# A change to a kernel

A Trainium2 kernel in raw Bass. Each change is traced through the code before it is run; then its result is given, and at the end why.

## The inputs

The reference program's inputs, by name, type and shape:

~~~text
x: float32 [16, 224, 512]
ctx_1024: float32 [16, 750, 512]
L0_attn_wq: float32 [512, 512]
L0_attn_aq: float32 [16, 512]
L0_attn_bq: float32 [512, 16]
L0_attn_wk: float32 [512, 512]
L0_attn_ak: float32 [16, 512]
L0_attn_bk: float32 [512, 16]
L0_attn_wv: float32 [512, 512]
L0_attn_av: float32 [16, 512]
L0_attn_bv: float32 [512, 16]
L0_attn_wo: float32 [512, 512]
L0_attn_ao: float32 [16, 512]
L0_attn_bo: float32 [512, 16]
L0_xattn_sa_wq: float32 [512, 512]
L0_xattn_sa_bq: float32 [512]
L0_xattn_sa_wk: float32 [512, 512]
L0_xattn_sa_bk: float32 [512]
L0_xattn_sa_wv: float32 [512, 512]
L0_xattn_sa_bv: float32 [512]
L0_xattn_ln1_g: float32 [512]
L0_xattn_ln1_b: float32 [512]
L0_xattn_ca_wq: float32 [512, 512]
L0_xattn_ca_bq: float32 [512]
L0_xattn_ca_wk: float32 [512, 512]
L0_xattn_ca_bk: float32 [512]
L0_xattn_ca_wv: float32 [512, 512]
L0_xattn_ca_bv: float32 [512]
L0_xattn_ln2_g: float32 [512]
L0_xattn_ln2_b: float32 [512]
L0_xattn_fc1_w: float32 [512, 2048]
L0_xattn_fc1_b: float32 [2048]
L0_xattn_fc2_w: float32 [2048, 512]
L0_xattn_fc2_b: float32 [512]
L0_xattn_ln3_g: float32 [512]
L0_xattn_ln3_b: float32 [512]
L0_ffn_w1: float32 [2048, 512]
L0_ffn_b1: float32 [2048]
L0_ffn_w2: float32 [512, 2048]
L0_ffn_b2: float32 [512]
~~~

## The kernel

This version passes the check below. Parts that the changes do not touch are left out, as marked.

~~~python
from contextlib import ExitStack
import math
import concourse.bass as bass
from concourse import mybir
ALU = mybir.AluOpType
ACT = mybir.ActivationFunctionType
AX = mybir.AxisListType
F32 = mybir.dt.float32
F16 = mybir.dt.float16
BF16 = mybir.dt.bfloat16
P = 128
D = 512
DC = D // P
T = 224
HD = 32
GH = P // HD
G = D // P
TILES = (0, T - P)
S_ACT = 16.0
S_W = 256.0
UNSPLIT = 1.0 / (S_ACT * S_W)
RESPLIT = S_ACT * UNSPLIT
S_QK = S_ACT * S_ACT
ROOT = math.sqrt(HD)
EXP_SCALE = 1.0 / (S_QK * ROOT)
LIFT = math.log(4096.0) * ROOT
MASK_LHS, MASK_RHS = 1024.0, -60000.0
EPS = 1e-5
MAGIC = 1.5 * 2.0 ** 23
VW = 2 * HD + 1
ST_RING = 3
FF = 2048
class Semaphores(ExitStack):
    def __init__(self):
        super().__init__()
        self.handles = []
    def enter_context(self, context):
        self.handles.append(super().enter_context(context))
        return self.handles[-1]
class Batch:
    def __init__(self, first, i=None, turns=1):
        self.first, self.i, self.turns = first, i, turns
        self.par = first % 2
    def __add__(self, n):
        return Batch(self.first + n, self.i, self.turns)
    def exists(self, total):
        return self.i is not None or 0 <= self.first < total
    def val(self, f):
        v = f(self.first)
        if self.i is None:
            return v
        step = f(self.first + 2) - v
        assert all(f(self.first + 2 * t) == v + step * t for t in range(self.turns)) and v >= 0, (v, step)
        return self.i * step + v if step else v
    def number(self):
        return self.first if self.i is None else self.i * 2 + self.first
def wait(eng, sem, value):
    if not isinstance(value, int) or value > 0:
        eng.wait_ge(sem, value)
def wait_apart(eng, sem, value, passed):
    wait(eng, sem, value)
    if not isinstance(value, int):
        eng.sem_inc(passed, 1)
# ... lines 64 to 76 left out
class WeightSplit:
    def __init__(self, nc, sems, st, tag, pieces, loras, ring, ps=None):
        def sem(name):
            return sems.enter_context(nc.semaphore(f"{tag}_{name}"))
        self.pieces, self.loras, self.ring, self.ps = pieces, loras, ring, ps
        self.w_loaded = [sem(f"w_loaded{n}") for n in range(ring)]
        self.ab_loaded, self.w_hi_done, self.w_lo_done = sem("ab_loaded"), sem("w_hi_done"), sem("w_lo_done")
        self.lora_full, self.merged = sem("lora_full"), sem("merged")
        self.n_lora = sum(x is not None for x in loras)
        self.stage = st.enter_context(nc.sbuf_tensor(f"{tag}_stage", [P, ring, 4, 512], F32))
        if self.n_lora:
            self.ab = st.enter_context(nc.sbuf_tensor(f"{tag}_ab", [16, self.n_lora, 2, 512], F32))
    def sync(self, sp):
        for n, lora in enumerate(self.loras):
            if lora is not None:
                for k in range(2):
                    sp.dma_start(self.ab[:, n, k, :], lora[k]).then_inc(self.ab_loaded, 16)
        for n, (src, _, _) in enumerate(self.pieces):
            if n >= self.ring:
                sp.wait_ge(self.w_lo_done, n - self.ring + 1)
            sp.dma_start(self.stage[:, n % self.ring], src).then_inc(self.w_loaded[n % self.ring], 16)
    def tensor(self, pe):
        for n in range(self.n_lora):
            if n == 0:
                pe.wait_ge(self.ab_loaded, 32 * self.n_lora)
            else:
                pe.wait_ge(self.merged, n)
            for c in range(4):
                last = pe.matmul(self.ps[:, c, :], self.ab[:, n, 0, c * P:(c + 1) * P], self.ab[:, n, 1, :],
                                 start=True, stop=True)
            last.then_inc(self.lora_full, 1)
        pe.wait_ge(self.w_lo_done, len(self.pieces))
    def scalar(self, act):
        for n, (_, hi, _) in enumerate(self.pieces):
            if self.loras[n] is not None:
                act.wait_ge(self.merged, n + 1)
            else:
                act.wait_ge(self.w_loaded[n % self.ring], 16 * (n // self.ring + 1))
            act.mul(hi, self.stage[:, n % self.ring], S_W).then_inc(self.w_hi_done, 1)
    def vector(self, dve):
        for n, (_, hi, lo) in enumerate(self.pieces):
            stage = self.stage[:, n % self.ring]
            dve.wait_ge(self.w_loaded[n % self.ring], 16 * (n // self.ring + 1))
            if self.loras[n] is not None:
                dve.wait_ge(self.lora_full, n + 1)
                dve.scalar_tensor_tensor(stage, self.ps[:, :, :], 1.0 / 16, stage,
                                         ALU.mult, ALU.add).then_inc(self.merged, 1)
                dve.wait_ge(self.merged, n + 1)
            dve.wait_ge(self.w_hi_done, n + 1)
            dve.scalar_tensor_tensor(lo, stage, S_W, hi, ALU.mult, ALU.subtract).then_inc(self.w_lo_done, 1)
def attention(nc, sems, tag, x_in, kv_in, x_out, w, loras, biases, norm, causal, full_slots):
    NB = x_in.shape[0]
    cross = kv_in is not None
    has_wo = len(w) == 4
    KT = kv_in.shape[1] if cross else T
    NCH = 6 if cross else 2
    KC = KT // NCH
    QTILES = (2 if cross else 1) * GH
    PAIRS = NCH // 2 * GH
    HALF = PAIRS // 2
    split_slots = [s for s in range(2) if s not in full_slots]
    N_SPLIT, N_FULL = len(split_slots), len(full_slots)
    O_WIDTH = [HD + 1 if s in full_slots else VW for s in range(2)]
    O_AT = [0, O_WIDTH[0]]
    OW = sum(O_WIDTH)
    st = ExitStack()
    def sb(name, shape, dt):
        return st.enter_context(nc.sbuf_tensor(f"{tag}_{name}", shape, dt))
    def sem(name):
        return sems.enter_context(nc.semaphore(f"{tag}_{name}"))
    with st:
        w_hi = sb("w_hi", [P, DC, 512 * len(w)], F16)
        w_lo = sb("w_lo", [P, DC, 512 * len(w)], F16)
        ps_all = st.enter_context(nc.psum_tensor(f"{tag}_ps", [P, 8, 512], F32))
# ... lines 151 to 166 left out
        vf = sb("vf", [KC, G, NCH, 2 * N_FULL, HD + 1], F32) if N_FULL else None
# ... lines 168 to 198 left out
        spill = nc.dram_tensor(f"{tag}_spill", [2, P, 2 * T + 2 * KT], F16).ap()
# ... lines 200 to 205 left out
        proj_full, proj_hi, proj_free = sem("proj_full"), sem("proj_hi"), sem("proj_free")
# ... lines 207 to 217 left out
        IN_JOBS = ({0: ["x0", "x1"], 1: ["c0", "c1"], 2: ["c2", "c3"], 3: ["c4", "c5"]} if cross
                   else {2: ["x0", "x1"]})
        UNIT_JOBS = ["q", "k0", "k1", "v0", "v1"] if cross else ["qk", "v0"]
        HALVED = ["k0", "k1", "v0"] if cross else []
        LAST_K = "k1" if cross else "qk"
        STACK_DMAS = 5
        LAST_V = "v1" if cross else "v0"
        OUT_JOBS = {1: ["ot0", "ot1"], 2: ["y0", "y1"]} if has_wo else {}
        UNSPLIT_JOBS = ["y0", "y1", "row"]
        ALL_JOBS = [k for d in (IN_JOBS, OUT_JOBS) for ks_ in d.values() for k in ks_] + UNIT_JOBS + ["row"]
        AHEAD = 2 if cross else 1
        NORM_STEP = 3 if has_wo else 1
        STORE_STEP = 1 if has_wo else 3
        def prologue():
            def inputs(b):
                for g in sorted(IN_JOBS):
                    for kind in IN_JOBS[g]:
                        yield kind, Batch(b), 0, 0
            def loads(b):
                yield "load", Batch(b), 0, 0
                for n in range(3 if cross else 0):
                    yield "load c", Batch(b), 0, n
# ... lines 240 to 243 left out
            def unit(g):
                for kind in UNIT_JOBS:
                    if kind in HALVED:
                        yield kind, Batch(0), g, "first half"
                    yield kind, Batch(0), g, 0
                yield "spill", Batch(0), g, 0
                yield "stack", Batch(0), g, 0
# ... lines 251 to 327 left out
        def epilogue():
            yield "evacuate", Batch(NB - 1), G - 1, 1
            for g in sorted(OUT_JOBS):
                for kind in OUT_JOBS[g]:
                    yield kind, Batch(NB - 1), 0, 0
            if has_wo:
                yield "store", Batch(NB - 2), 0, 0
            yield "norm", Batch(NB - 1), 0, 0
            yield "apply", Batch(NB - 1), 0, 0
            yield "store", Batch(NB - 1), 0, 0
# ... lines 338 to 343 left out
        for kind, b, g, n in whole:
# ... lines 345 to 348 left out
        def run(eng, perform):
            for event in prologue():
                perform(*event)
            def body(b):
                for g in range(G):
                    for event in step(b, g):
                        perform(*event)
            over_batches(eng, NB, body)
            for event in epilogue():
                perform(*event)
        def job_no(kind, b, g):
            return b.val(lambda k: job_index[kind, k, g]), job_index[kind, b.first, g] % 2
        def no(b, g, per_unit, n):
            return b.val(lambda k: (G * k + g) * per_unit + n)
        def slot(n):
            return n % HALF % 2
        def head(n):
            return n // HALF + 2 * slot(n)
        def chunk(n):
            return n % HALF // 2 * 2
        def p_buffer(n):
            return n % 4 if N_SPLIT != 1 else n % 4 // 2
        def split_no(g, n):
            return (g * PAIRS + n) // (2 // N_SPLIT) + 1
        def probabilities_ready(b, g, n):
            if slot(n) in full_slots:
                return exp_done, no(b, g, PAIRS, n + 1)
            return lo_done, b.val(lambda k: G * k * PAIRS * N_SPLIT // 2 + split_no(g, n))
        def st_bank(g, n):
            m = g * PAIRS + n
            return 1 if not cross and m == G * PAIRS - 1 else m % ST_RING
        def st_free(b, g, n):
            m = g * PAIRS + n
            back = next(d for d in range(1, G * PAIRS) if st_bank(0, (m - d) % (G * PAIRS)) == st_bank(g, n))
            if m < back and b.i is None and b.first == 0:
                return exp_done, 0
            past = m - back
            return probabilities_ready(b + (past // (G * PAIRS)), past // PAIRS % G, past % PAIRS)
        def done_before(b, g, per_unit, n, ring):
            return b.val(lambda k: max((G * k + g) * per_unit + n - ring + 1, 0))
        def inputs_split(k):
            return job_index[kv_name, k, 0] if cross or k < 2 else job_index[LAST_V, k - 1, 3]
        def stack_count(b, g, own):
            return b.val(lambda k: 16 * STACK_DMAS * ((G * k + g) // 2 + own))
        def destination(kind, b, g, part):
# ... lines 394 to 414 left out
            return vs[:, g, c0:c1, :, cols] if N_SPLIT else None, KC, (c1 - c0) * P, dict(c=c1 - c0, h=GH)
        def slot_heads(values, slots):
            return values[:, :, 2 * slots[0]:2 * slots[-1] + 2, :]
        def source(kind, b, g, bank):
            _, parts, n, dims = destination(kind, b, g, 0)
            ps = ps_proj[0:parts, bank, 0:n]
            if dims is None:
                return ps
            if "h" in dims:
                return ps.rearrange("p (c h t) -> p c h t", **dims)
            return ps.rearrange("p (c t) -> p c t", **dims)
        def job_scale(kind):
            return S_ACT if kind[0] in "xco" else RESPLIT
        block = st.enter_context(nc.Block())
        @block.sync
        def _(sp):
            if biases is not None:
                sp.dma_start(b_row[:, :], biases[:, 0:2 * D]).then_inc(bias_in, 16)
            def perform(kind, b, g, part):
# ... lines 434 to 454 left out
                elif kind == "residual":
                    if has_wo:
                        wait_apart(sp, proj_free, b.val(lambda k: job_index["y1", k - 2, 0] + 1 if k >= 2 else 0),
                                   passed)
                    else:
# ... lines 460 to 463 left out
                elif kind == "spill":
                    wait_apart(sp, proj_free, b.val(lambda k: job_index[LAST_K, k, g] + 1), passed)
                    wait(sp, stacked[g % 2], stack_count(b, g, 0))
                    sp.dma_start(spill[g % 2], proj[:, g % 2, :]).then_inc(spilled[g % 2], 16)
                elif kind == "stack":
                    sp.wait_ge(spilled[g % 2], b.val(lambda k: 16 * ((G * k + g) // 2 + 1)))
                    heads = spill[g % 2].rearrange("(h d) n -> d h n", d=HD)
                    sp.dma_start(qk_stack[0:HD, g], heads[:, :, T:2 * T + KT]).then_inc(stacked[g % 2], 16)
                    for r, q_at in ((HD, T), (2 * HD, 0)):
                        sp.dma_start(qs[r:r + HD, g], heads[:, :, q_at:q_at + T]).then_inc(stacked[g % 2], 16)
                        sp.dma_start(ks[r:r + HD, g], heads[:, :, 2 * T + KT:]).then_inc(stacked[g % 2], 16)
                elif kind == "row":
                    wait(sp, proj_free, b.val(lambda k: job_index[kind, k, g] + 1))
                    sp.dma_start(qs[96:97, g, :, :], mrow[:, g % 2, :]).then_inc(mrow_in[g % 2], 16)
                elif kind == "store":
# ... lines 479 to 487 left out
        def _(pe):
            pe.wait_ge(const_pool, 1)
            pe.wait_ge(const_dve, 1)
            def transposes(bank, n, tiles):
                for rows, chunks, at in tiles:
                    for c in range(chunks):
                        k = rows.shape[0]
                        last = pe.transpose(ps_proj[:, bank, c * n + at:c * n + at + k],
                                            rows[:, c * P:(c + 1) * P], ident[0:k, 0:k])
                return last
            def split_product(out, left, right, first=True, halves=(0, 1)):
                for c in range(DC):
                    if c // (DC // 2) in halves:
                        for n, (i, j) in enumerate(((0, 0), (0, 1), (1, 0))):
                            mm = pe.matmul(out, left(i, c), right(j, c), start=first and c == 0 and n == 0,
                                           stop=c == DC - 1 and n == 2)
                return mm
            def perform(kind, b, g, n):
# ... lines 506 to 510 left out
                elif kind in ALL_JOBS:
                    job, bank = job_no(kind, b, g)
                    halves = (0, 1) if kind not in HALVED else (0,) if n == "first half" else (1,)
                    if 0 in halves:
                        wait(pe, proj_free, b.val(lambda k: max(job_index[kind, k, g] - 1, 0)))
                    w_part = (w_hi, w_lo)
                    if kind in ("x0", "x1"):
# ... lines 518 to 535 left out
                    elif kind in ("y0", "y1"):
                        pe.wait_ge(proj_free, b.val(lambda k: job_index["ot1", k, 0] + 1))
                        q0 = TILES[int(kind[1])]
                        last = split_product(ps_proj[:, bank, :], lambda i, c: ot[:, i, c, q0:q0 + P],
                                             lambda j, c: w_part[j][:, c, 3 * D:4 * D])
                    else:
                        pe.wait_ge(proj_free, b.val(lambda k: inputs_split(k) + 1))
                        if kind[0] == "v":
                            c0, c1 = (0, min(4, NCH)) if kind == "v0" else (4, NCH)
# ... lines 545 to 567 left out
                elif kind == "max":
# ... lines 569 to 577 left out
                    else:
                        wait(pe, max_done, done_before(b, g, QTILES, n, 2))
                        for t in range(2):
# ... lines 581 to 585 left out
                            last = pe.matmul(ps_qk[:, n % 2, t * T + k0:t * T + k1],
                                             qs[0:96, g, n, TILES[t]:TILES[t] + P], ks[0:96, g, n, k0:k1],
                                             start=not first, stop=not causal or first)
                            if causal and not first:
                                last = pe.matmul(ps_qk[:, n % 2, t * T + TILES[t]:t * T + T], mask_eye[:, :],
                                                 mask_q[:, t, TILES[t]:T], start=False, stop=True)
                    last.then_inc(qk_full, 1)
                elif kind == "scores":
# ... lines 594 to 596 left out
                    bank = st_bank(g, n)
                    h, c0 = head(n), chunk(n)
                    for c in (c0, c0 + 1):
                        first = causal and c > 0
                        q0, at = (c * KC if causal else 0), (c - c0) * T
                        if first:
                            pe.matmul(ps_st[0:KC, bank, at:at + T], mask_eye[0:KC, 0:KC], mask_k[:, c, :],
                                      start=True, stop=False)
                        last = pe.matmul(ps_st[0:KC, bank, at + q0:at + T], ks[:, g, h, c * KC:(c + 1) * KC],
                                         qs[:, g, h, q0:T], start=not first, stop=not causal or first)
                        if causal and not first:
                            last = pe.matmul(ps_st[0:KC, bank, at:at + KC], mask_eye[0:KC, 0:KC],
                                             mask_k[:, c, 0:KC], start=False, stop=True)
                    last.then_inc(st_full, 1)
                elif kind == "values":
                    if n % HALF == 0:
                        wait(pe, pv_evac, no(b, g, 2, n // HALF))
                    if n == 0:
                        pe.wait_ge(proj_free, b.val(lambda k: job_index[LAST_V, k, g] + 1))
                    pe.wait_ge(*probabilities_ready(b, g, n))
                    s, c0, buf = slot(n), chunk(n), p_buffer(n)
                    for c in (c0, c0 + 1):
                        for t, q0 in enumerate(TILES):
                            at = (c - c0) * T + q0
                            first = n % HALF == 0 and c == 0 and t == 0
                            final = n % HALF == HALF - 1 and c == NCH - 1 and t == 1
                            if s in full_slots:
                                last = pe.matmul(ps_pv[:, t, O_AT[s]:O_AT[s] + HD + 1], p_full[:, buf, at:at + P],
                                                 vf[:, g, c, 2 * full_slots.index(s) + n // HALF, :],
                                                 start=first, stop=final)
                                continue
                            both = [(p_hi[:, buf, at:at + P], VW), (p_lo[:, buf, at:at + P], HD + 1)]
                            for k, (left, cols) in enumerate(both if c == 0 else both[::-1]):
                                last = pe.matmul(ps_pv[:, t, O_AT[s]:O_AT[s] + cols], left,
                                                 vs[:, g, c, 2 * split_slots.index(s) + n // HALF, 0:cols],
                                                 start=first and k == 0, stop=final and k == 1)
                    last.then_inc(pv_done, 1)
            run(pe, perform)
        @block.scalar
        def _(act):
            act.wait_ge(const_dve, 1)
            def perform(kind, b, g, n):
                if n == "first half":
                    return
                if kind == "weights":
                    weights.scalar(act)
                elif kind in ALL_JOBS and kind not in UNSPLIT_JOBS:
                    job, bank = job_no(kind, b, g)
                    if kind in ("q", "qk"):
                        wait(act, spilled[g % 2], b.val(lambda k: 16 * ((G * k + g) // 2)))
                    act.wait_ge(proj_full, b.val(lambda k: job_index[kind, k, g] + 1))
                    out, src = destination(kind, b, g, 0)[0], source(kind, b, g, bank)
                    if kind[0] == "v":
                        if N_FULL:
                            c0, c1 = (0, min(4, NCH)) if kind == "v0" else (4, NCH)
                            last = act.mul(vf[:, g, c0:c1, :, 0:HD], slot_heads(src, full_slots), RESPLIT)
                        if N_SPLIT:
                            last = act.mul(out, slot_heads(src, split_slots), RESPLIT)
                        last.then_inc(proj_hi, 1)
                    else:
                        act.mul(out, src, job_scale(kind)).then_inc(proj_hi, 1)
                elif kind == "scores":
                    act.wait_ge(st_full, no(b, g, PAIRS, n + 1))
                    wait(act, pv_done, done_before(b, g, PAIRS, n, 4))
                    scores = ps_st[0:KC, st_bank(g, n), 0:2 * T]
                    if slot(n) in full_slots:
                        act.activation(p_full[:, p_buffer(n), :], scores, ACT.Exp, scale=EXP_SCALE
                                       ).then_inc(exp_done, 1)
                    else:
                        act.activation(p_hi[:, p_buffer(n), :], scores, ACT.Exp, scale=EXP_SCALE)
                        act.activation(scores, scores, ACT.Exp, scale=EXP_SCALE).then_inc(exp_done, 1)
                elif kind == "evacuate":
                    act.wait_ge(pv_done, no(b, g, PAIRS, HALF * (n + 1)))
                    if n == 0:
                        wait(act, o_done, done_before(b, g, 1, 0, 2))
                        wait(act, rden_done, done_before(b, g, 1, 0, 2))
                    act.copy(o_raw[:, g % 2, :, OW * n:OW * (n + 1)], ps_pv).then_inc(pv_evac, 1)
            run(act, perform)
        @block.vector
        def _(dve):
            if N_SPLIT:
                dve.memset(vs[:, :, :, :, HD:HD + 1], S_ACT)
            if N_FULL:
                dve.memset(vf[:, :, :, :, HD:HD + 1], S_ACT)
            dve.memset(ks[96:97, :, :, :], S_QK).then_inc(const_dve, 1)
            if biases is not None:
                dve.wait_ge(bias_in, 16)
                dve.tensor_scalar(b_pair[0:1, :], b_row[:, :], S_W, None, ALU.mult).then_inc(b_split, 1)
                dve.wait_ge(b_split, 1)
                dve.scalar_tensor_tensor(b_lo[:, :], b_row[:, :], S_W, b_pair[0:1, :], ALU.mult,
                                         ALU.subtract).then_inc(b_split, 1)
                dve.memset(ones[:, :], S_ACT).then_inc(b_split, 1)
            def perform(kind, b, g, n):
                if n == "first half":
                    return
                if kind == "weights":
                    weights.vector(dve)
                elif kind in ALL_JOBS:
                    job, bank = job_no(kind, b, g)
                    if kind[0] == "y":
                        t = int(kind[1])
                        dve.wait_ge(proj_full, b.val(lambda k: job_index[kind, k, g] + 1))
                        if t == 0:
                            wait(dve, yn_done, b.val(lambda k: 2 * k))
                            dve.wait_ge(x_res_in[b.par], b.val(lambda k: 32 * (k // 2 + 1)))
                        last = dve.scalar_tensor_tensor(z[:, t, :], ps_proj[:, bank, :], UNSPLIT,
                                                        x_res[:, b.par, t, :], ALU.mult, ALU.add)
                        last.then_inc(proj_free, 1)
                    elif kind == "row":
                        dve.wait_ge(proj_full, b.val(lambda k: job_index[kind, k, g] + 1))
                        wait(dve, mrow_in[g % 2], b.val(lambda k: 16 * ((G * k + g) // 2)))
                        dve.tensor_scalar(mrow[:, g % 2, :], ps_proj[0:GH, bank, 0:T], -1.0 / S_QK, LIFT,
                                          ALU.mult, ALU.add).then_inc(proj_free, 1)
                    elif kind[0] == "v" and not N_SPLIT:
                        dve.wait_ge(proj_hi, b.val(lambda k: hi_index[kind, k, g] + 1))
                        dve.sem_inc(proj_free, 1)
                    else:
                        dve.wait_ge(proj_hi, b.val(lambda k: hi_index[kind, k, g] + 1))
                        src = source(kind, b, g, bank)
                        if kind[0] == "v":
                            src = slot_heads(src, split_slots)
                        dve.scalar_tensor_tensor(destination(kind, b, g, 1)[0], src,
                                                 job_scale(kind), destination(kind, b, g, 0)[0],
                                                 ALU.mult, ALU.subtract).then_inc(proj_free, 1)
                elif kind == "max":
                    dve.wait_ge(qk_full, no(b, g, QTILES, n + 1))
                    if cross:
                        h, t = n // 2, n % 2
                        dve.tensor_reduce(mx[:, g, t, h:h + 1], ps_qk[:, :, 0:KT // 2], AX.XY, ALU.max
                                          ).then_inc(max_done, 1)
                    else:
                        dve.tensor_reduce(mx[:, g, :, n], ps_qk[:, n % 2, 0:2 * T].rearrange("p (t k) -> p t k", t=2),
                                          AX.X, ALU.max).then_inc(max_done, 1)
                elif kind == "scores" and slot(n) in split_slots:
                    dve.wait_ge(exp_done, no(b, g, PAIRS, n + 1))
                    buf = p_buffer(n)
                    dve.tensor_tensor(p_lo[:, buf, :], ps_st[0:KC, st_bank(g, n), 0:2 * T], p_hi[:, buf, :],
                                      ALU.subtract).then_inc(lo_done, 1)
                elif kind == "evacuate" and n == 1:
                    dve.wait_ge(pv_evac, no(b, g, 2, 2))
                    wait(dve, o_done, done_before(b, g, 1, 0, 2))
                    halves = o_raw[:, g % 2, :, :].rearrange("p t (j v) -> p t j v", j=2)
                    for s in range(2):
                        last = dve.reciprocal(rden[:, g % 2, s, :, :].unsqueeze(3),
                                              halves[:, :, :, O_AT[s] + HD:O_AT[s] + HD + 1])
                    last.then_inc(rden_done, 1)
                elif kind == "norm":
                    if has_wo:
                        dve.wait_ge(proj_free, b.val(lambda k: job_index["y1", k, 0] + 1))
                    else:
                        dve.wait_ge(z_done, b.val(lambda k: k + 1))
# ... lines 748 to 753 left out
                elif kind == "apply":
# ... lines 755 to 759 left out
                    for t in range(2):
                        dve.tensor_scalar((y if norm is None else yn)[:, t, :], z[:, t, :], mv[:, t, 0:1],
                                          rstd[:, t:t + 1], ALU.subtract, ALU.mult).then_inc(yn_done, 1)
            run(dve, perform)
        @block.gpsimd
        def _(pool):
            pool.memset(neghalf[:, :], -0.5)
            if causal:
                pool.memset(mask_q[:, :, :], 0.0)
                pool.memset(mask_k[:, :, :], 0.0)
                pool.memset(mask_eye[:, :], 0.0)
            pool.memset(ident[:, :], 0.0).then_inc(masks_clear, 1)
            pool.wait_ge(masks_clear, 1)
            if causal:
                for t, q0 in enumerate(TILES):
                    pool.affine_select(out=mask_q[:, t, :], in_=mask_q[:, t, :], compare_op=ALU.is_ge,
                                       fill=MASK_RHS, base=q0, pattern=[[-1, T]], channel_multiplier=1)
                for c in range(NCH):
                    pool.affine_select(out=mask_k[:, c, :], in_=mask_k[:, c, :], compare_op=ALU.is_ge,
                                       fill=MASK_RHS, base=-c * KC, pattern=[[1, T]], channel_multiplier=-1)
# ... lines 780 to 788 left out
            def perform(kind, b, g, n):
                if kind == "evacuate" and n == 1:
# ... lines 791 to 793 left out
                    for s in split_slots:
                        at = O_AT[s]
                        pool.tensor_tensor(o_sum[:, split_slots.index(s), :, :, :], halves[:, :, :, at:at + HD],
                                           halves[:, :, :, at + HD + 1:at + VW], ALU.add).then_inc(osum_done, 1)
                    wait(pool, osum_done, no(b, g, N_SPLIT, N_SPLIT))
                    pool.wait_ge(rden_done, no(b, g, 1, 1))
# ... lines 800 to 839 left out
class BiasSplit:
    def __init__(self, nc, sems, st, tag, biases):
        self.biases = biases
        self.row_in, self.hi_done, self.lo_done, self.lo_placed = (
            sems.enter_context(nc.semaphore(f"{tag}_{n}")) for n in ("row_in", "row_hi", "row_lo", "row_placed"))
        self.rows = [st.enter_context(nc.sbuf_tensor(f"{tag}_row{n}", [1, pair.shape[1]], F32))
                     for n, (_, pair) in enumerate(biases)]
        self.lows = [st.enter_context(nc.sbuf_tensor(f"{tag}_low{n}", [1, pair.shape[1]], F16))
                     for n, (_, pair) in enumerate(biases)]
    def sync(self, sp):
        for row, (src, _) in zip(self.rows, self.biases):
            sp.dma_start(row[:, :], src).then_inc(self.row_in, 16)
    def placed(self, sp):
        sp.wait_ge(self.lo_done, len(self.biases))
        for low, (_, pair) in zip(self.lows, self.biases):
            sp.dma_start(pair[1:2, :], low[:, :]).then_inc(self.lo_placed, 16)
        sp.wait_ge(self.lo_placed, 16 * len(self.biases))
    def vector(self, dve):
        dve.wait_ge(self.row_in, 16 * len(self.biases))
        for row, (_, pair) in zip(self.rows, self.biases):
            dve.tensor_scalar(pair[0:1, :], row[:, :], S_W, None, ALU.mult).then_inc(self.hi_done, 1)
        dve.wait_ge(self.hi_done, len(self.biases))
        for row, low, (_, pair) in zip(self.rows, self.lows, self.biases):
            dve.scalar_tensor_tensor(low[:, :], row[:, :], S_W, pair[0:1, :], ALU.mult, ALU.subtract
                                     ).then_inc(self.lo_done, 1)
class TernaryWeights:
    STEPS = 4
    def __init__(self, nc, sems, st, tag, mats, w_mean):
        def sem(name):
            return sems.enter_context(nc.semaphore(f"{tag}_{name}"))
# ... lines 870 to 873 left out
        self.stages = [st.enter_context(nc.sbuf_tensor(f"{tag}_stage{n}", [P, DC * FF], F32))
                       for n in range(len(mats))]
        self.sums = st.enter_context(nc.sbuf_tensor(f"{tag}_sums", [P, len(mats)], F32))
        self.inverse = st.enter_context(nc.sbuf_tensor(f"{tag}_inverse", [P, len(mats)], F32))
        self.ones = st.enter_context(nc.sbuf_tensor(f"{tag}_ones", [P, P], F32))
        self.ps = st.enter_context(nc.psum_tensor(f"{tag}_ps", [P, 512], F32))
    def sync(self, sp):
        for n, (src, _) in enumerate(self.mats):
            sp.dma_start(self.stages[n][:, :].rearrange("p (c n) -> p c n", c=src.shape[1]), src
                         ).then_inc(self.w_in[n], 16)
    def tensor(self, pe):
        pe.wait_ge(self.ones_set, 1)
        for n in range(len(self.mats)):
            pe.wait_ge(self.sums_done, n + 1)
            if n:
                pe.wait_ge(self.step, self.STEPS * (n - 1) + 1)
            pe.matmul(self.ps[:, 0:1], self.ones[:, :], self.sums[:, n:n + 1], start=True, stop=True
                      ).then_inc(self.total_full, 1)
    def scalar(self, act):
        for n, (_, out) in enumerate(self.mats):
            act.wait_ge(self.w_in[n], 16)
            act.activation(out, self.stages[n][:, :], ACT.Abs, accum_out=self.sums[:, n:n + 1]
                           ).then_inc(self.sums_done, 1)
# ... lines 897 to 899 left out
            def link(instruction, k):
                instruction.then_inc(self.step, 1)
                dve.wait_ge(self.step, self.STEPS * n + k)
# ... lines 903 to 909 left out
def feed_forward(nc, sems, tag, x_in, x_skip, x_out, fc1, fc1_b, fc2, fc2_b, norm, bit1, bit1_b, bit2, bit2_b):
    T, TILES = 2 * P, (0, P)
    x_in, x_skip, x_out = (a.rearrange("b t d -> (b t) d").rearrange("(n t) d -> n t d", t=T)
                           for a in (x_in, x_skip, x_out))
    NB = x_in.shape[0]
    FC = FF // P
    FB = FF // 512
    st = ExitStack()
    def sb(name, shape, dt):
        return st.enter_context(nc.sbuf_tensor(f"{tag}_{name}", shape, dt))
    def sem(name):
        return sems.enter_context(nc.semaphore(f"{tag}_{name}"))
    with st:
# ... lines 923 to 934 left out
        with ExitStack() as stages:
# ... lines 936 to 940 left out
            b1_in = stages.enter_context(nc.sbuf_tensor(f"{tag}_b1_in", [P, FC], F32))
# ... lines 942 to 944 left out
            def _(sp):
                sp.dma_start(b1_in[:, :], fc1_b).then_inc(b1_loaded, 16)
                bias_split.sync(sp)
                ternary.sync(sp)
                split.sync(sp)
                bias_split.placed(sp)
            @block.tensor
            def _(pe):
                ternary.tensor(pe)
            @block.scalar
            def _(act):
                ternary.scalar(act)
                split.scalar(act)
            @block.vector
            def _(dve):
                dve.wait_ge(b1_loaded, 16)
                dve.tensor_scalar(b1_cols[:, :], b1_in[:, :], S_ACT, None, ALU.mult)
                bias_split.vector(dve)
                ternary.vector(dve)
                split.vector(dve)
# ... lines 965 to 988 left out
        ps_f = st.enter_context(nc.psum_tensor(f"{tag}_ps_f", [P, 2, 512], F32))
        ps_c = st.enter_context(nc.psum_tensor(f"{tag}_ps_c", [P, 2, 512], F32))
        ps_g = st.enter_context(nc.psum_tensor(f"{tag}_ps_g", [P, 2, 512], F32))
        ps_d = st.enter_context(nc.psum_tensor(f"{tag}_ps_d", [P, 2, 512], F32))
# ... lines 993 to 1003 left out
        F_JOBS = ["x0", "x1"] + [f"f{n}" for n in range(FC // 2)]
        G_JOBS = ["xq"] + [f"g{n}" for n in range(2 * FB)] + [f"h{n}" for n in range(FC // 4)]
        NF, NG = len(F_JOBS), len(G_JOBS)
        C0_PARTS = [f"c0 part {n}" for n in range(2 * FB)]
        def step(b):
            def is_(n):
                return (b + n).exists(NB)
# ... lines 1011 to 1053 left out
        def run(eng, perform):
            def body(b):
                for event in step(b):
                    perform(*event)
            over_batches(eng, NB, body)
            body(Batch(NB))
            body(Batch(NB + 1))
        def nth(b, per_batch, n):
            return b.val(lambda k: per_batch * k + n)
        def ring(b, per_batch, n):
            return b.val(lambda k: max(per_batch * k + n - 1, 0))
        def f_bank(b, kind):
            return (NF * b.par + F_JOBS.index(kind)) % 2
        def g_bank(b, kind):
            return (NG * b.par + G_JOBS.index(kind)) % 2
        X_DVE, X_POOL, X_ACT = 15, 7, 2
        H_DVE, H_POOL = 10, 1
        Y_DVE, Y_POOL = 3, 3
        block = st.enter_context(nc.Block())
        @block.sync
        def _(sp):
            def perform(kind, b):
# ... lines 1076 to 1080 left out
                elif kind == "skip":
                    if b.i is None and b.first == 0:
                        for dst, src in ((gain, norm[0]), (shift, norm[1]), (bb1, bit1_b), (bb2, bit2_b)):
                            sp.dma_start(dst[:, :], src.partition_broadcast(P)).then_inc(vectors_in, 16)
                    wait_apart(sp, x_pool, b.val(lambda k: max(X_POOL * (k - 1) + 4, 0)), passed)
                    for t, q0 in enumerate(TILES):
# ... lines 1087 to 1205 left out
        def _(dve):
            dve.memset(ones[:, :], S_ACT).then_inc(const_dve, 1)
            def link(instruction, chain, b, per_batch, n):
                instruction.then_inc(chain, 1)
                wait_apart(dve, chain, nth(b, per_batch, n), passed)
            def row_stats(rows, which, chain, b, per_batch, n):
                for t in range(2):
                    last = dve.bn_stats(stats[:, which, t, :], rows[:, t, :])
                link(last, chain, b, per_batch, n)
                for t in range(2):
                    last = dve.bn_aggr(mv[:, which, t, :], stats[:, which, t, :])
                last.then_inc(chain, 1)
            def normalize(out, rows, which):
                for t in range(2):
                    last = dve.tensor_scalar(out[:, t, :], rows[:, t, :], mv[:, which, t, 0:1],
                                             rstd[:, which, t:t + 1], ALU.subtract, ALU.mult)
                return last
            def scales(which, chain, b, per_batch, n, pool_chain, pool_count, columns):
                src = square_sum[:, which, :, 0:columns]
                link(dve.tensor_reduce(ms[:, which, :], src, AX.X, ALU.add), chain, b, per_batch, n)
                dve.tensor_scalar(ms[:, which, :], ms[:, which, :], 1.0 / (D if which == 0 else FF), EPS,
                                  ALU.mult, ALU.add).then_inc(chain, 1)
                dve.wait_ge(pool_chain, pool_count)
                link(dve.tensor_tensor(clipped[:, which, :], peak[:, which, :], rms[:, which, :], ALU.mult),
# ... lines 1230 to 1237 left out
            def perform(kind, b):
# ... lines 1239 to 1245 left out
                elif kind in ("c0", "c1"):
# ... lines 1247 to 1251 left out
                    dve.scalar_tensor_tensor(z[:, t, :], ps_c[:, t, :], UNSPLIT, x_rows[:, b.par, t, :],
                                             ALU.mult, ALU.add).then_inc(z_done, 1)
                elif kind == "norm3":
                    if b.i is None and b.first == 0:
# ... lines 1256 to 1286 left out
                elif kind in G_JOBS:
# ... lines 1288 to 1290 left out
                    dve.scalar_tensor_tensor(hg[:, n // FB, cols], ps_g[:, bank, :], to_real[:, 0, n // FB:n // FB + 1],
                                             bb1[:, cols], ALU.mult, ALU.add).then_inc(g_free, 1)
                elif kind[0:4] == "gelu":
                    n = int(kind[4])
# ... lines 1295 to 1311 left out
                elif kind in ("d0", "d1"):
# ... lines 1313 to 1316 left out
                    dve.scalar_tensor_tensor(z2[:, t, :], ps_d[:, t, :], to_real[:, 1, t:t + 1], x5[:, t, :],
                                             ALU.mult, ALU.add).then_inc(z2_done, 1)
                elif kind == "last":
                    dve.wait_ge(y_pool, nth(b, Y_POOL, 1))
# ... lines 1321 to 1327 left out
        def _(pool):
# ... lines 1329 to 1337 left out
            def link(instruction, chain, b, per_batch, n):
                instruction.then_inc(chain, 1)
                wait_apart(pool, chain, nth(b, per_batch, n), passed)
            def root(which, chain, b, per_batch, n):
                link(pool.tensor_scalar(ve[:, which, :], mv[:, which, :, 1], EPS, None, ALU.add), chain, b, per_batch, n)
                pool.tensor_tensor(rstd[:, which, :], ve[:, which, :], neghalf[:, :], ALU.pow).then_inc(chain, 1)
            def rows_of(vector):
                return vector[:, :].unsqueeze(1).to_broadcast([P, 2, D])
            def perform(kind, b):
# ... lines 1347 to 1351 left out
                    wait_apart(pool, x_dve, nth(b, X_DVE, 2), passed)
                    root(0, x_pool, b, X_POOL, 1)
                elif kind == "apply3":
                    wait_apart(pool, x_dve, nth(b, X_DVE, 3), passed)
                    link(pool.tensor_tensor(z[:, :, :], z[:, :, :], rows_of(gain), ALU.mult), x_pool, b, X_POOL, 3)
                    pool.wait_ge(skip_done, nth(b, 1, 1))
                    pool.tensor_tensor(z[:, :, :], z[:, :, :], skip_rows[:, :, :], ALU.add).then_inc(x_pool, 1)
                elif kind == "norm5":
                    wait_apart(pool, x_dve, nth(b, X_DVE, 5), passed)
                    root(1, x_pool, b, X_POOL, 5)
                elif kind == "x_scale":
                    wait_apart(pool, x_dve, nth(b, X_DVE, 9), passed)
                    pool.tensor_tensor(rms[:, 0, :], ms[:, 0, :], neghalf[:, :], ALU.pow).then_inc(x_pool, 1)
                elif kind == "h_scale":
                    wait_apart(pool, h_dve, nth(b, H_DVE, 4), passed)
                    pool.tensor_tensor(rms[:, 1, :], ms[:, 1, :], neghalf[:, :], ALU.pow).then_inc(h_pool, 1)
                elif kind == "d1":
                    wait_apart(pool, z2_done, nth(b, 2, 2), passed)
                    link(pool.tensor_tensor(z2[:, :, :], z2[:, :, :], rows_of(bb2), ALU.add), y_pool, b, Y_POOL, 1)
                elif kind == "last":
                    wait_apart(pool, y_dve, nth(b, Y_DVE, 2), passed)
                    root(2, y_pool, b, Y_POOL, 2)
            run(pool, perform)
def decoder_layer(nc, x, ctx, attn, loras, sa, sa_bias, ln1, ca, ca_bias, ln2, fc1, fc1_b, fc2, fc2_b, ln3,
                  bit1, bit1_b, bit2, bit2_b, out):
    x1, x2, x3 = (nc.dram_tensor(n, list(x.shape), F32).ap() for n in ("x1", "x2", "x3"))
    phases = [
        lambda sems: attention(nc, sems, "causal", x, None, x1, attn, loras, None, None, True, (0,)),
        lambda sems: attention(nc, sems, "self", x1, None, x2, sa, [None] * 3, sa_bias, ln1, False, (0,)),
        lambda sems: attention(nc, sems, "cross", x2, ctx, x3, ca, [None] * 3, ca_bias, ln2, False, (0,)),
        lambda sems: feed_forward(nc, sems, "ffn", x3, x1, out, fc1, fc1_b, fc2, fc2_b, ln3,
                                  bit1, bit1_b, bit2, bit2_b)]
    for n, phase in enumerate(phases):
        with Semaphores() as sems:
            phase(sems)
            if n + 1 < len(phases):
                with nc.Block() as block:
                    @block.sync
                    def _(sp):
                        for handle in sems.handles:
                            sp.sem_clear(handle)
def kernel(**inputs):
    import numpy as np
    import concourse.bacc as bacc
    from concourse.bass_utils import run_bass_kernel_spmd
    nc = bacc.Bacc("TRN2", target_bir_lowering=False, num_devices=1)
    arrays = {}
    def give(name, a):
        a = np.ascontiguousarray(a)
        arrays[name] = a
        return nc.dram_tensor(name, a.shape, mybir.dt.from_np(a.dtype), kind="ExternalInput").ap()
    def row(prefix, *names):
        return give(prefix + "_row", np.concatenate([inputs[n] for n in names]).reshape(1, -1))
    x, ctx = give("x", inputs["x"]), give("ctx", inputs["ctx_1024"])
    attn = [give("attn_w" + n, inputs["L0_attn_w" + n].T) for n in "qkvo"]
    loras = [(give("attn_a" + n, inputs["L0_attn_a" + n]), give("attn_b" + n, inputs["L0_attn_b" + n].T))
             for n in "qkvo"]
    sa = [give("sa_w" + n, inputs["L0_xattn_sa_w" + n]) for n in "qkv"]
    ca = [give("ca_w" + n, inputs["L0_xattn_ca_w" + n]) for n in "qkv"]
    sa_bias = row("sa_b", *["L0_xattn_sa_b" + n for n in "qkv"])
    ca_bias = row("ca_b", *["L0_xattn_ca_b" + n for n in "qkv"])
    ln1, ln2, ln3 = ((row(f"ln{k}_g", f"L0_xattn_ln{k}_g"), row(f"ln{k}_b", f"L0_xattn_ln{k}_b")) for k in (1, 2, 3))
    fc1, fc2 = give("fc1", inputs["L0_xattn_fc1_w"]), give("fc2", inputs["L0_xattn_fc2_w"])
    fc1_b = give("fc1_b_columns", np.asarray(inputs["L0_xattn_fc1_b"]).reshape(-1, P).T)
# ... lines 1416 to 1418 left out
    out = nc.dram_tensor("out", inputs["x"].shape, F32, kind="ExternalOutput").ap()
    decoder_layer(nc, x, ctx, attn, loras, sa, sa_bias, ln1, ca, ca_bias, ln2, fc1, fc1_b, fc2, fc2_b, ln3,
                  bit1, bit1_b, bit2, bit2_b, out)
    result = run_bass_kernel_spmd(nc, [arrays], core_ids=[0])
    return result.results[0]["out"]
~~~

## The check

Each version is built for the chip and then run in the instruction-level simulator with its race detector on. The run must end, and the outputs must be finite and agree with the reference within bounds. A version can fail by a data race, a semaphore race, a deadlock, NaN or inf, wrong values, a read of memory that it has not written, or a refusal by the build. The simulator fills memory that was never written with NaN and refuses most reads of bytes that still belong to an earlier tile.

## Change 1, to the kernel above

~~~diff
--- before.py
+++ after.py
@@ -1376,9 +1376,9 @@
                   bit1, bit1_b, bit2, bit2_b, out):
     x1, x2, x3 = (nc.dram_tensor(n, list(x.shape), F32).ap() for n in ("x1", "x2", "x3"))
     phases = [
-        lambda sems: attention(nc, sems, "causal", x, None, x1, attn, loras, None, None, True, (0,)),
-        lambda sems: attention(nc, sems, "self", x1, None, x2, sa, [None] * 3, sa_bias, ln1, False, (0,)),
-        lambda sems: attention(nc, sems, "cross", x2, ctx, x3, ca, [None] * 3, ca_bias, ln2, False, (0,)),
+        lambda sems: attention(nc, sems, "causal", x, None, x1, attn, loras, None, None, True, ()),
+        lambda sems: attention(nc, sems, "self", x1, None, x2, sa, [None] * 3, sa_bias, ln1, False, ()),
+        lambda sems: attention(nc, sems, "cross", x2, ctx, x3, ca, [None] * 3, ca_bias, ln2, False, (0, 1)),
         lambda sems: feed_forward(nc, sems, "ffn", x3, x1, out, fc1, fc1_b, fc2, fc2_b, ln3,
                                   bit1, bit1_b, bit2, bit2_b)]
     for n, phase in enumerate(phases):
~~~

### Trace

1. The diff has one hunk with three altered arguments.
   - "causal": `full_slots` goes from `(0,)` to `()`. This touches `vs`, `vf`, `p_hi`, `p_lo`, `O_WIDTH`, `ps_pv`, `lo_done` and `osum_done`.
   - "self": the same change.
   - "cross": `full_slots` becomes `(0, 1)`. This touches `vf`, `p_full`, `exp_done`, `proj_free` and the `N_SPLIT == 0` branches.

2. Causal and self constants: `split_slots=[0,1]`, N_SPLIT=2, N_FULL=0, `O_WIDTH=[65,65]`, `O_AT=[0,65]`, OW=130. NCH=2 gives PAIRS=4 and HALF=2. `vf` is None. Is it touched? The memset sits under `if N_FULL`, the ACT write under `if N_FULL`, and the PE read under `s in full_slots`. It is never touched.

3. Value accumulation with OW=130. Pair n=0 has slot 0 and c=0, t=0: the order is `p_hi` with 65 columns and `start=True`, then `p_lo` with 33. The t=1 and slot 1 writes carry no start. That works only if both t regions share one bank: 2·130·4 = 1040 B, below 2048 B. The Trainium skill's PSUM page states that first_mm clears the bits of the whole 2 KiB bank, and later groups on disjoint columns overwrite. At c=0, `p_hi` covers all 65 columns before `p_lo` adds. At n=1, c=1, t=1, the reversed order puts `stop` on `p_hi`. The allocation of `ps_pv` is left out.

4. Counts for N_SPLIT=2. `split_no(g,n)` = 4g+n+1; the batch term is 4·k·4·2//2 = 16k. DVE increments `lo_done` once on each of 16 pairs per batch. First pair: 1; g=2, n=1: 10; last: 16. These agree.

5. Probability buffers: `p_buffer` = n%4. ACT waits `pv_done` ≥ 4g+n−3 through `done_before(..., 4)`. At g=1, n=0 the value is 1, so pair 0, the last reader of buffer 0, is done. `p_lo` is written after that pair's `exp_done`, hence later still. For g=3, n=3 the value is 12, which covers pair 11. `st_free` now always gives `lo_done`, after DVE's read of the score bank.

6. Cross constants: N_SPLIT=0, N_FULL=2, `O_WIDTH=[33,33]`, OW=66, NCH=6, PAIRS=12, HALF=6. Does `2 // N_SPLIT` divide by zero? Every slot is in `full_slots`, so `probabilities_ready` returns before `split_no` is evaluated. `destination` has `if N_SPLIT else None`. DVE's `scores` event is skipped.

7. Cross values: `slot_heads(src, (0,1))` is 0:4, which fills `vf` heads 0..3. PE reads index `2*s + n//6`, equal to `head(n)`. ACT's `last` is bound by the N_FULL write. The ones column comes from the memset on `vf`. `p_full` and `vf` are the pair the passing slot 0 already multiplies, and PE waits `exp_done` n+1. Buffer n%4 is guarded by `pv_done`, and 12 is a multiple of 4.

8. Pool with N_SPLIT=0: `wait(pool, osum_done, no(b,g,0,0))`. `val` yields v=0 and step=0, returns 0, and `wait` skips it. The assembly lines and the `o_sum` allocation are left out.

9. `proj_free` in cross: for v0, DVE runs `wait_ge(proj_hi, ...)` then `dve.sem_inc(proj_free, 1)`. Can this overtake k1's engine increment? PE admits v0 with `job_index - 1`, which requires k0 freed, not k1. The Trainium skill's PSUM page warns that a sequencer increment waits for dispatch, not completion. `spill` waits on LAST_K+1 and could in principle be met early. Nothing printed waits for k1's subtract before the increment, so this suspicion stays open. Which events lie between, and whether the detector models it, are not visible.

10. Reads of `vf` are safe from that increment: it follows the wait for v1's `proj_hi`, and PE waits LAST_V+1. A reuse of the bank is equally behind ACT's read.

11. Space for visible cross buffers: `vf` grows from 6336 to 12672 B per partition, against a former `vs` of 4·6·2·65·2 = 6240 B. The probability buffers keep their total if sized by ring, and `o_raw` shrinks. In causal, `vs` gains 2080 B and `vf` loses 2112 B. Growth is small.

12. Weighing: indices and counts close on printed lines, and so do PSUM groups and zero-slot guards, apart from the left-out allocations and assembly lines. The riskiest new access is `spill` reading k1's low half after the bare `sem_inc`, possible rather than certain; no printed line closes it. Finite wrong values have no source, since full precision only tightens cross and the split is the existing scheme. The forecast is a pass, with a semaphore race as the main alternative.

Verdict before the run: it passes the check (chance of passing: 60 in 100).

### Result

The version failed with a semaphore race.

~~~text
SemaphoreRace: DVE (I-21647) increments semaphore 231:cross_proj_free from 11 to 12 and is not ordered after SP (I-12636)'s wait for it >= 11, which can be met by DVE (I-21645) (incremented it to 11) and also by this update: on hardware the wait may pass after either.
~~~

## Trying a fix

Step 9 found it: I-21645 is likely `k1`'s subtract, raising `cross_proj_free` to 11, I-21647 `v0`'s bare increment to 12, and I-12636 the `spill` wait for 11. The repair must hold every bare increment until the earlier jobs' increments have landed.

~~~diff
--- before.py
+++ after.py
@@ -710,4 +710,5 @@
                     elif kind[0] == "v" and not N_SPLIT:
                         dve.wait_ge(proj_hi, b.val(lambda k: hi_index[kind, k, g] + 1))
+                        wait(dve, proj_free, b.val(lambda k: job_index[kind, k, g]))
                         dve.sem_inc(proj_free, 1)
                     else:
~~~

Jobs raise `proj_free` in index order, so the new wait sees all earlier increments, `k1`'s subtract included, before the bare one. For `v1` the count already includes `v0`. DVE waits only for its own earlier work, so no cycle arises, and `b.val` takes the same index expression as existing waits. The left-out pool and output lines with `N_SPLIT` of 0, and the pairing of register waits in batch loops, remain the risk; a pass is more likely. Chance of passing: 82 in 100.

The patched version passed the check.

The run confirms that waiting for `job_index` on `proj_free` before the bare increment closes the race; the patched version was not run on a chip. The patch cures the fault and keeps all three altered arguments. It adds one order: the DVE sequencer may not go past a cross v job until the earlier jobs' increments have landed. The assignment of the message's instructions to `k1`, `v0` and `spill` rests partly on left-out lines of the event order.

## Why change 1 failed

The deciding rule is on the PSUM page of the Trainium skill: semaphore operations run on the sequencer, which waits for earlier instructions to be dispatched, not completed. Before the change `N_SPLIT` was 1, so each v job's increment hung on a DVE `scalar_tensor_tensor`, queued behind the subtract in a strict FIFO.

A chip could be harmed (not run): `spill` may copy `proj` before k1's low half is written.

The trace in hindsight. Step 9 found the overtaking `sem_inc` and the early `spill` wait, then left the matter open as something the detector might not model. Step 12 ranked it below a pass, although the check names a semaphore race as a failure. Counting the eight cross input jobs and `q`, `k0`, `k1` gives 11 for k1 and 12 for v0, with PE's wait for v0 at 10. That would have shown before the run that two increments can meet the wait for 11.

Step 10 says that reuse of the bank is behind ACT's read. That covers v0's bank but misses k1's: jobs k1 and v1 have indices 10 and 12 and share a bank. v1 waits for `proj_free` 11, so an early `sem_inc` could let PE overwrite the bank that DVE still reads for k1. The wait in the patched version closes this too.

Step 5 says that `st_free` now always gives `lo_done`. For the first uses of the banks it still returns `exp_done, 0`, a wait that is skipped. This had no part in the failure.

To carry over. When a changed parameter activates a branch with a standalone `sem_inc` on a semaphore that engine instructions also increment, count the values around it. For each wait that does not count the standalone increment, check that the increment is ordered after that wait or after the increments that the wait counts. Where neither order holds, expect a semaphore race.
